# A change to a kernel

A Trainium2 kernel in raw Bass. Each change is traced through the code before it is run; then its result is given, and at the end why.

## The kernel

This version passes the check below. Parts that the changes do not touch are left out, as marked.

~~~python
import numpy as np
import concourse.bass as bass
from concourse import mybir
from contextlib import ExitStack
def build_block(nc, x, wq, wk, wv, wproj, q_w, k_w, sub_w, ffn_w, ffn_ws, ffn_xs, out):
    f32, f32r, bf16 = mybir.dt.float32, mybir.dt.float32r, mybir.dt.bfloat16
    i32, u8 = mybir.dt.int32, mybir.dt.uint8
    ALU, ACT, AX = mybir.AluOpType, mybir.ActivationFunctionType, mybir.AxisListType
    P = 128
    T, C = x.shape[0], x.shape[1]
    D = q_w.shape[0]
    H = wq.shape[1] // D
    NT = T // P
    KT = C // P
    NPAIR = NT // 2
    EPS = 1e-5
    SCALE = float(D) ** -0.5
    BIG = 1e30
    E4M3_MAX = 448.0
    ORDER = [3, 4, 2, 5, 1, 6, 0, 7]
    GROUPS = [sorted(ORDER[:4], reverse=True), sorted(ORDER[4:], reverse=True)]
    RANK = {i: (g, GROUPS[g].index(i)) for g in range(2) for i in GROUPS[g]}
    CHUNKS = [[(j, min(j + 4, i + 1)) for j in range(0, i + 1, 4)] for i in ORDER]
    CHUNK0 = [sum(len(c) for c in CHUNKS[:s]) for s in range(NT + 1)]
    CPH = CHUNK0[NT]
    WIDE = 4
    NEEDS = [max(ORDER[:s + 1]) // 2 + 1 for s in range(NT)]
    def past(eng, sem, count):
        if not isinstance(count, int) or count > 0:
            eng.wait_ge(sem, count)
    ctx = ExitStack()
    with ctx:
        def sb(name, shape, dt=f32):
            return ctx.enter_context(nc.sbuf_tensor(name, shape, dt))
        def pb(name, shape, dt=f32):
            return ctx.enter_context(nc.psum_tensor(name, shape, dt))
        def sem(name):
            return ctx.enter_context(nc.semaphore(name))
        ident = sb("ident", [P, P])
        ident_b = sb("ident_b", [P, P], bf16)
        minus_half = sb("minus_half", [P, NT])
        slopes = sb("slopes", [P, H])
        dist = sb("dist", [P, T])
        acc = sb("acc", [P, NT, C])
        xT_hi = sb("xT_hi", [P, KT, T], f32r)
        xT_lo = sb("xT_lo", [P, KT, T], f32r)
        w_raw = sb("w_raw", [P, 2, KT, 3 * D])
        w_hi = sb("w_hi", [P, 2, KT, 3 * D], f32r)
        w_lo = sb("w_lo", [P, 2, KT, 3 * D], f32r)
        wp_raw = sb("wp_raw", [P, 2, C])
        wp_hi = sb("wp_hi", [P, 2, C], f32r)
        wp_lo = sb("wp_lo", [P, 2, C], f32r)
        stage = sb("stage", [P, 2, 2, 3 * D])
        squares = sb("squares", [P, 2, 2 * D])
        qk_ms = sb("qk_ms", [P, 2, 4])
        qk_r = sb("qk_r", [P, 2, 4])
        qk_n = sb("qk_n", [P, 2, 2, 2, D])
        turned = sb("turned", [P, 2, 4 * P])
        qk_raw = sb("qk_raw", [P, 2, 4 * P])
        passed = [nc.dram_tensor(f"passed{b}", (P, 4 * P), f32, kind="Internal").ap() for b in range(2)]
        qT_hi = sb("qT_hi", [P, 2, T], f32r)
        qT_lo = sb("qT_lo", [P, 2, T], f32r)
        kT_hi = sb("kT_hi", [P, 2, T], f32r)
        kT_lo = sb("kT_lo", [P, 2, T], f32r)
        v_hi = sb("v_hi", [P, 2, NT, D], f32r)
        v_lo = sb("v_lo", [P, 2, NT, D], f32r)
        bias = sb("bias", [P, 2, T])
        probs = sb("probs", [P, 2, T])
        neg_max = sb("neg_max", [P, 2, NT])
        row_sum = sb("row_sum", [P, 2, 2, 4])
        pT_hi = [sb(f"pT_hi{g}", [P, WIDE, 4 * P], f32r) for g in range(2)]
        pT_lo = [sb(f"pT_lo{g}", [P, WIDE, 4 * P], f32r) for g in range(2)]
        pT_hi_far = [sb(f"pT_hi_far{g}", [P, GROUPS[g][0] + 1 - WIDE, 2 * P], f32r) for g in range(2)]
        pT_lo_far = [sb(f"pT_lo_far{g}", [P, GROUPS[g][0] + 1 - WIDE, 2 * P], f32r) for g in range(2)]
        yT_hi = sb("yT_hi", [P, 2, 4 * P], f32r)
        yT_lo = sb("yT_lo", [P, 2, 4 * P], f32r)
        y_raw = sb("y_raw", [P, 2, 4 * P])
        y_sq = sb("y_sq", [P, 4 * P])
        y_ms = sb("y_ms", [P, 2, 4])
        y_el2 = sb("y_el2", [P, 2, 4])
        y_r = sb("y_r", [P, 2, 4])
        q_col = sb("q_col", [P, 4])
        stats = sb("stats", [P, NT, 6])
        mean_var = sb("mean_var", [P, NT, 2])
        rstd = sb("rstd", [P, NT])
        xs_b = sb("xs_b", [P, 1], bf16)
        ffn_s = sb("ffn_s", [P, 4])
        w8 = sb("w8", [P, KT, C], mybir.dt.from_np(np.dtype("uint8")))
        wb = sb("wb", [P, KT, C], bf16)
        w8T = sb("w8T", [P, KT, C], bf16)
        xqT = sb("xqT", [P, KT, P], bf16)
        x_u = sb("x_u", [P, KT * P])
        x_m = sb("x_m", [P, KT * P])
        score_big = pb("score_big", [P, 1024])
        score_small = pb("score_small", [P, 512])
        pT_ps = [pb(f"pT_ps{b}", [P, 512]) for b in range(2)]
        yT_ps = pb("yT_ps", [P, 512])
        qkv_ps = pb("qkv_ps", [P, 512])
        misc = pb("misc", [P, 512])
        x_loaded = [sem(f"x_loaded{n}") for n in range(4)]
        small_loaded = sem("small_loaded")
        w8_loaded = sem("w8_loaded")
        w_loaded = [sem(f"w_loaded{b}") for b in range(2)]
        wp_loaded = [sem(f"wp_loaded{b}") for b in range(2)]
        w_split = sem("w_split")
        wp_split = sem("wp_split")
        const_ready = sem("const_ready")
        pool_step = sem("pool_step")
        dve_step = sem("dve_step")
        xn_ready = sem("xn_ready")
        xT_ready = sem("xT_ready")
        xT_hi_done = sem("xT_hi_done")
        xT_read = sem("xT_read")
        var_ready = sem("var_ready")
        rstd_ready = sem("rstd_ready")
        wb_ready = sem("wb_ready")
        w8T_ready = sem("w8T_ready")
        w8T_read = sem("w8T_read")
        ffn_scaled = sem("ffn_scaled")
        x_stepped = sem("x_stepped")
        x_clipped = sem("x_clipped")
        x_masked = sem("x_masked")
        x_step_ready = sem("x_step_ready")
        xq_ready = sem("xq_ready")
        ffn_ready = sem("ffn_ready")
        ffn_added = sem("ffn_added")
        qkv_ready = sem("qkv_ready")
        qkv_read = sem("qkv_read")
        qk_squared = sem("qk_squared")
        qk_meansq = sem("qk_meansq")
        qk_normed = sem("qk_normed")
        qk_summed = sem("qk_summed")
        qk_r_ready = sem("qk_r_ready")
        w_hi_done = sem("w_hi_done")
        wp_scaled = sem("wp_scaled")
        wp_hi_done = sem("wp_hi_done")
        wq_col_ready = sem("wq_col_ready")
        qkT_ready = sem("qkT_ready")
        qkT_hi_done = sem("qkT_hi_done")
        v_hi_done = sem("v_hi_done")
        v_split = sem("v_split")
        bias_ready = sem("bias_ready")
        scores_ready = sem("scores_ready")
        scores_masked = sem("scores_masked")
        probs_ready = sem("probs_ready")
        pT_ready = sem("pT_ready")
        pT_hi_done = sem("pT_hi_done")
        pT_split = sem("pT_split")
        yT_ready = sem("yT_ready")
        y_hi_done = sem("y_hi_done")
        y_squared = sem("y_squared")
        y_split = sem("y_split")
        y_copied = sem("y_copied")
        y_turned = sem("y_turned")
        y_summed = sem("y_summed")
        y_meaned = sem("y_meaned")
        el2_ready = sem("el2_ready")
        y_normed = sem("y_normed")
        proj_ready = sem("proj_ready")
        proj_added = sem("proj_added")
        blocks_turned = sem("blocks_turned")
        qk_put = sem("qk_put")
        qk_moved = sem("qk_moved")
        qk_split = sem("qk_split")
        stored = sem("stored")
        block = ctx.enter_context(nc.Block())
        wq_v = wq.rearrange("(k p) (h d) -> p k h d", p=P, d=D)
        wk_v = wk.rearrange("(k p) (h d) -> p k h d", p=P, d=D)
        wv_v = wv.rearrange("(k p) (h d) -> p k h d", p=P, d=D)
        wp_v = wproj.rearrange("(h p) c -> p h c", p=P)
        x_v = x.rearrange("(t p) c -> p t c", p=P)
        out_v = out.rearrange("(t p) c -> p t c", p=P)
        def over_heads(eng, body):
            body(0, 0, None, 0)
            body(1, 1, 0, 1)
            with eng.Fori(1, H // 2 - 1) as pair:
                body(pair * 2, 0, pair, None)
                body(pair * 2 + 1, 1, None, pair + 1)
            body(H - 2, 0, NT - 1, None)
            body(H - 1, 1, None, None)
        def scale_qk(eng, h, k):
            eng.tensor_tensor(
                qk_n[:, k % 2], stage_of(h, k)[:, :, 0:2 * D].rearrange("p t (a d) -> p t a d", d=D),
                qk_r[:, k % 2, :].rearrange("p (t a) -> p t a", a=2).unsqueeze(3).broadcast_to([P, 2, 2, D]),
                ALU.mult).then_inc(qk_normed, 1)
        w8T_ps = misc[:, :].bitcast(bf16)
        WARM_UP = 24
        KEEP_WARM = 10
        def qkv_bank(h, k):
            return yT_ps if isinstance(h, int) and k % 2 and (h == 0 or h == 1 and k <= 5) else qkv_ps
        def xT_bank(n):
            return (pT_ps[0][:, :], pT_ps[1][:, :], misc[:, :], score_small[:, :])[n]
        def first_ps(k):
            return (score_big[:, 0:4 * P], score_big[:, 4 * P:8 * P], misc[:, :], pT_ps[1][:, :])[k]
        def stage_of(h, k):
            if isinstance(h, int) and h == 0 and k >= 2:
                room = (turned if k == 2 else qk_raw)[:, :, :].rearrange("p b n -> p (b n)")
                return room[:, 0:6 * D].rearrange("p (t n) -> p t n", t=2)
            return stage[:, k % 2]
        def squares_of(h, k):
            if isinstance(h, int) and h == 0 and k % 2:
                return y_raw[:, 0, :].rearrange("p (t n) -> p t n", t=2)
            return squares[:, :, :]
        def bias_xn(t):
            return bias[:, t // 4, (t % 4) * C:(t % 4 + 1) * C]
        def is_last(h):
            return isinstance(h, int) and h == H - 1
        def is_first(h):
            return isinstance(h, int) and h == 0
        def has_head(h):
            return not (isinstance(h, int) and h >= H)
        def ss_ps(h, g):
            if is_last(h):
                return qkv_ps[:, :] if g == 0 else score_big[:, 4 * P:8 * P]
            return misc[:, :] if g == 0 else yT_ps[:, :]
        def proj_ps(h, g, half):
            if is_last(h):
                return (score_small[:, :], score_big[:, 0:4 * P], qkv_ps[:, :], misc[:, :])[2 * g + half]
            return (misc[:, :], yT_ps[:, :], qkv_ps[:, :], misc[:, :])[2 * g + half]
        def pT_at(near, far, g, a, b):
            return near[g][:, a:b, :] if b <= WIDE else far[g][:, a - WIDE:b - WIDE, :]
        def by_block(ap):
            return ap.rearrange("p (t a c) -> p t a c", t=2, a=4)
        def moved(k, which):
            return qk_raw[:, k % 2, :].rearrange("p (a t w c) -> p t w a c", a=4, t=2, w=2)[:, :, which]
        def score_at(i):
            w = (i + 1) * P
            if i < 4:
                return score_small, 0, [(0, w)]
            if w == 640:
                return score_big, 128, [(0, 384), (384, 640)]
            return score_big, 0, [(0, 512), (512, w)]
        @block.sync
        def _(sp):
            for n in range(4):
                quarter = slice(n * NT // 4, (n + 1) * NT // 4)
                sp.dma_start(acc[:, quarter, :], x_v[:, quarter, :]).then_inc(x_loaded[n], 16)
            def load_w(h, par):
                for n, w in enumerate((wq_v, wk_v, wv_v)):
                    sp.dma_start(w_raw[:, par, :, n * D:(n + 1) * D], w[:, :, h, :]).then_inc(w_loaded[par], 16)
            def load_wp(h, par):
                sp.dma_start(wp_raw[:, par, :], wp_v[:, h, :]).then_inc(wp_loaded[par], 16)
            def move_qk(h, k):
                m = NPAIR * (h - 1) + k
                sp.wait_ge(blocks_turned, m + 1)
                sp.nop(nofuse=True)
                past(sp, qk_moved, 64 * (m - 1))
                sp.nop(nofuse=True)
                sp.dma_start(passed[k % 2], turned[:, k % 2, :]).then_inc(qk_put, 16)
                sp.wait_ge(qk_put, 16 * (m + 1))
                sp.nop(nofuse=True)
                sp.wait_ge(qk_split, m + NPAIR - 1)
                sp.nop(nofuse=True)
                if isinstance(h, int) and h == 1 and k < 2:
                    sp.wait_ge(v_split, NPAIR)
                    sp.wait_ge(qk_normed, NPAIR)
                for b in range(4):
                    sp.dma_start(qk_raw[32 * b:32 * b + 32, k % 2, :].rearrange("i (a r) -> i a r", a=4),
                                 passed[k % 2].rearrange("(a i) (b r) -> b i a r", a=4, b=4)[b]).then_inc(qk_moved, 16)
            load_w(0, 0)
            load_w(1, 1)
            load_wp(0, 0)
            def head(h, par, tile, after):
                if has_head(h + 2):
                    sp.wait_ge(w_split, h + 1)
                    load_w(h + 2, par)
                if not is_last(h):
                    past(sp, wp_split, h)
                    load_wp(h + 1, 1 - par)
                    for k in range(NPAIR):
                        move_qk(h + 1, k)
            over_heads(sp, head)
            for g in range(2):
                for n, i in enumerate(GROUPS[g]):
                    if n % 2 == 0:
                        sp.wait_ge(proj_added, 4 * (H - 1) + 2 * g + n // 2 + 1)
                    sp.dma_start(out_v[:, i, :], acc[:, i, :]).then_inc(stored, 16)
            sp.wait_ge(stored, 16 * NT)
        @block.gpsimd
        def _(pool):
            steps = [0]
            def link(ins):
                steps[0] += 1
                ins.then_inc(pool_step, 1)
                pool.wait_ge(pool_step, steps[0])
            def then_x(ins, t, step):
                ins.then_inc(x_stepped, 1)
                pool.wait_ge(x_stepped, t * 3 + step)
                pool.nop(nofuse=True)
            pool.memset(minus_half[:, :], -0.5)
            link(pool.memset(ident[:, :], 0.0))
            pool.affine_select(out=ident[:, :], in_=ident[:, :], compare_op=ALU.not_equal, fill=1.0, base=0,
                               pattern=[[-1, P]], channel_multiplier=1).then_inc(const_ready, 1)
            pool.wait_ge(const_ready, 1)
            pool.tensor_copy(ident_b[:, :], ident[:, :]).then_inc(const_ready, 1)
            for h in range(H):
                pool.memset(slopes[:, h:h + 1], float(np.float32(2.0 ** (-0.5 * (h + 1)))))
            link(pool.iota(dist[:, :], pattern=[[-1, T]], base=T - P, channel_multiplier=1,
                           allow_small_or_imprecise_dtypes=True))
            pool.affine_select(out=dist[:, :], in_=dist[:, :], compare_op=ALU.is_ge, fill=BIG, base=T - P,
                               pattern=[[-1, T]], channel_multiplier=1).then_inc(const_ready, 1)
            for n in range(2):
                at = slice(n * NT // 2, (n + 1) * NT // 2)
                pool.wait_ge(var_ready, n + 1)
                pool.tensor_tensor(rstd[:, at], rstd[:, at], minus_half[:, at], ALU.pow).then_inc(rstd_ready, 1)
            def split_w(h, par):
                pool.wait_ge(w_loaded[par], 48 * (h // 2 + 1) if isinstance(h, int) else (h - par) * 24 + 48)
                past(pool, qkv_ready, (h - 1) * NT)
                pool.nop(nofuse=True)
                pool.tensor_copy(w_hi[:, par], w_raw[:, par]).then_inc(w_hi_done, 1)
                pool.wait_ge(w_hi_done, h + 1)
                pool.tensor_tensor(w_lo[:, par], w_raw[:, par], w_hi[:, par].bitcast(f32),
                                   ALU.subtract).then_inc(w_split, 1)
            def split_wp(h, par):
                pool.wait_ge(wp_loaded[par], 16 * (h // 2 + 1) if isinstance(h, int) else (h - par) * 8 + 16)
                past(pool, proj_ready, (h - 1) * 4)
                pool.nop(nofuse=True)
                pool.tensor_scalar(wp_raw[:, par], wp_raw[:, par], q_col[:, 3:4], None,
                                   ALU.mult).then_inc(wp_scaled, 1)
                pool.wait_ge(wp_scaled, h + 1)
                pool.nop(nofuse=True)
                pool.tensor_copy(wp_hi[:, par], wp_raw[:, par]).then_inc(wp_hi_done, 1)
                pool.wait_ge(wp_hi_done, h + 1)
                pool.tensor_tensor(wp_lo[:, par], wp_raw[:, par], wp_hi[:, par].bitcast(f32),
                                   ALU.subtract).then_inc(wp_split, 1)
            def norm_qk(h, k):
                n = NPAIR * h + k
                pool.wait_ge(qk_meansq, n + 1)
                pool.tensor_tensor(qk_r[:, k % 2, :], qk_ms[:, k % 2, :], minus_half[:, 0:4],
# ... lines 330 to 333 left out
                if isinstance(h, int) and h == 1 and k < 2:
                    pool.wait_ge(qkT_ready, NPAIR - 1 + k)
                else:
                    pool.wait_ge(blocks_turned, n - NPAIR - 1)
                scale_qk(pool, h, k)
            def split_v(h, par, k):
                n = NPAIR * h + k
                pool.wait_ge(qkv_read, 2 * n + 2)
                past(pool, yT_ready, 2 * (h - 1))
                pool.nop(nofuse=True)
                v = stage_of(h, k)[:, :, 2 * D:3 * D]
                pool.tensor_copy(v_hi[:, par, 2 * k:2 * k + 2, :], v).then_inc(v_hi_done, 1)
                pool.wait_ge(v_hi_done, n + 1)
                pool.nop(nofuse=True)
                pool.tensor_tensor(v_lo[:, par, 2 * k:2 * k + 2, :], v, v_hi[:, par, 2 * k:2 * k + 2, :].bitcast(f32),
                                   ALU.subtract).then_inc(v_split, 1)
            def clip_x(t):
                tokens = slice(t * P, (t + 1) * P) if isinstance(t, int) else bass.ds(t * P, P)
                flat = x_u[:, :].rearrange("p (k t) -> p k t", t=P)
                then_x(pool.tensor_tensor(flat, xT_hi[:, :, tokens].bitcast(f32), xT_lo[:, :, tokens].bitcast(f32), ALU.add), t, 1)
                then_x(pool.tensor_scalar(x_u[:, :], x_u[:, :], ffn_s[:, 1:2], 1.0, ALU.mult, ALU.mult), t, 2)
                pool.tensor_scalar(x_u[:, :], x_u[:, :], E4M3_MAX, -E4M3_MAX, ALU.min, ALU.max).then_inc(x_clipped, 1)
            def round_x(t):
                pool.wait_ge(x_step_ready, t + 1)
                past(pool, ffn_ready, t)
                pool.nop(nofuse=True)
                then_x(pool.tensor_tensor(x_u[:, :], x_u[:, :], x_m[:, :], ALU.add), t, 3)
                pool.tensor_tensor(xqT[:, :, :].rearrange("p k t -> p (k t)"), x_u[:, :], x_m[:, :],
                                   ALU.subtract).then_inc(xq_ready, 1)
            def norm_y(h, g):
                pool.wait_ge(y_meaned, 2 * h + g + 1)
                pool.tensor_tensor(y_r[:, g, :], y_ms[:, g, :], minus_half[:, 0:4], ALU.pow).then_inc(y_normed, 1)
# ... lines 366 to 371 left out
            norm_qk(0, 3)
            for k in range(NPAIR):
                split_v(0, 0, k)
            pool.wait_ge(small_loaded, 80)
# ... lines 376 to 407 left out
        def _(pe):
            def product(dst, a_hi, a_lo, b_hi, b_lo, start=True, stop=True):
                pe.matmul(dst, a_hi, b_hi, start=start, stop=False)
                pe.matmul(dst, a_hi, b_lo, start=False, stop=False)
                return pe.matmul(dst, a_lo, b_hi, start=False, stop=stop)
            def project(h, par, k):
                if k == 0:
                    pe.wait_ge(w_split, h + 1)
                past(pe, qkv_read, NT * h + k - (1 if isinstance(h, int) and (h == 0 or h == 1 and k <= 6) else 0))
                if k == 0 and not (isinstance(h, int) and h <= 2):
                    pe.wait_ge(proj_added, 4 * (h - 3) + 3)
                for kt in range(KT):
                    at = (slice(None), kt, slice(k * P, (k + 1) * P))
                    last = product(qkv_bank(h, k)[:, 0:3 * D], xT_hi[at], xT_lo[at], w_hi[:, par, kt], w_lo[:, par, kt],
                                   start=kt == 0, stop=kt == KT - 1)
                last.then_inc(qkv_ready, 1)
            def transpose_first(k):
                pe.wait_ge(qk_normed, k + 1)
                for a in range(2):
                    for t in range(2):
                        last = pe.transpose(first_ps(k)[:, (2 * a + t) * P:(2 * a + t + 1) * P],
                                            qk_n[:, k % 2, t, a, :], ident[:, :])
                last.then_inc(qkT_ready, 1)
            def score(h, par, s):
                i, n = ORDER[s], NT * h + s
                if s == 0 or NEEDS[s] > NEEDS[s - 1]:
                    pe.wait_ge(qk_split, NPAIR * h + NEEDS[s])
                past(pe, scores_masked, n - 1)
                ps, at, parts = score_at(i)
                q = (slice(None), par, slice(i * P, (i + 1) * P))
                for a, b in parts:
                    last = product(ps[:, at + a:at + b], qT_hi[q], qT_lo[q], kT_hi[:, par, a:b], kT_lo[:, par, a:b])
                last.then_inc(scores_ready, 1)
            def transpose_probs(h, s):
                pe.wait_ge(probs_ready, NT * h + s + 1)
                for k, (a, b) in enumerate(CHUNKS[s]):
                    c = CPH * h + CHUNK0[s] + k
                    ps = pT_ps[(CHUNK0[s] + k) % 2]
                    past(pe, pT_split, c - 1)
                    if is_first(h) and s == 1 and k == 0:
                        pe.wait_ge(qk_split, NPAIR)
                    for j in range(a, b):
                        last = pe.transpose(ps[:, (j - a) * P:(j - a + 1) * P],
                                            probs[:, s % 2, j * P:(j + 1) * P], ident[:, :])
                    last.then_inc(pT_ready, 1)
            def attend(h, par, g, half):
# ... lines 454 to 456 left out
                if half == 0:
                    pe.wait_ge(pT_split, CPH * h + CHUNK0[4 * (g + 1)])
                    pe.wait_ge(v_split, NPAIR * h + GROUPS[g][0] // 2 + 1)
                    past(pe, y_split, 2 * h + g)
                    if g == 0:
                        past(pe, y_squared, 2 * h)
                    if g == 0 and is_first(h):
                        pe.wait_ge(qkv_read, NT + 6)
# ... lines 465 to 510 left out
            def transpose_x(n):
                half, kt = n // KT, n % KT
                pe.wait_ge(xn_ready, 4 * half + 4)
                for t in range(4):
                    last = pe.transpose(xT_bank(n)[:, t * P:(t + 1) * P],
                                        bias_xn(4 * half + t)[:, kt * P:(kt + 1) * P], ident[:, :])
                last.then_inc(xT_ready, 1)
            def warm(count):
                for _ in range(count):
                    pe.matmul(score_big[:, 0:4 * P], ident_b[:, :], ident_b[:, :].unsqueeze(1).broadcast_to([P, 4, P]),
                              start=True, stop=True)
            def transpose_w8():
                pe.wait_ge(wb_ready, 1)
                pe.wait_ge(qk_split, NPAIR)
                for o in range(KT):
                    for i in range(KT):
                        last = pe.transpose(w8T_ps[:, (i * KT + o) * P:(i * KT + o + 1) * P],
                                            wb[:, o, i * P:(i + 1) * P], ident_b[:, :])
                last.then_inc(w8T_ready, 1)
            def ffn(h, t):
                pe.wait_ge(xq_ready, t + 1)
                pe.wait_ge(y_split, 2 * h)
                for kt in range(KT):
                    last = pe.matmul(yT_ps[:, 0:C], xqT[:, kt, :], w8T[:, kt, :], start=kt == 0, stop=kt == KT - 1)
                last.then_inc(ffn_ready, 1)
# ... lines 536 to 572 left out
                        if not last:
                            project(h + 1, 1 - par, 2)
                        if not first:
                            attend(h - 1, 1 - par, 1, 1)
                    if s == 2:
                        if not first:
                            project_out(h - 1, 1 - par, 0, 0)
                        if not last:
                            project(h + 1, 1 - par, 4)
                    if s == 3:
                        if tile is not None:
                            ffn(h, tile)
                        if not last:
                            project(h + 1, 1 - par, 5)
                        if tile is not None:
                            pe.wait_ge(ffn_added, tile + 1)
                        if not first:
                            project_out(h - 1, 1 - par, 0, 1)
                    if s == 4:
                        if not last:
                            project(h + 1, 1 - par, 6)
                        if not first:
                            turn_y(h - 1, 1)
                    if s == 5:
                        attend(h, par, 0, 0)
                        if not last:
                            project(h + 1, 1 - par, 7)
                    if s == 6:
                        attend(h, par, 0, 1)
                        if not first:
                            project_out(h - 1, 1 - par, 1, 0)
                    if s == 7 and not first:
                        project_out(h - 1, 1 - par, 1, 1)
                    transpose_probs(h, s)
                    if s == 7 and first:
                        transpose_w8()
                    if s == 7 and has_head(h + 2):
                        project(h + 2, par, 0)
            over_heads(pe, head)
            turn_y(H - 1, 0)
            project_out(H - 1, 1, 0, 0)
            project_out(H - 1, 1, 0, 1)
            attend(H - 1, 1, 1, 0)
            attend(H - 1, 1, 1, 1)
            turn_y(H - 1, 1)
            project_out(H - 1, 1, 1, 0)
            project_out(H - 1, 1, 1, 1)
        @block.scalar
        def _(act):
            def copy_qkv(h, k):
                n, pair = NT * h + k, NPAIR * h + k // 2
                act.wait_ge(qkv_ready, n + 1)
                if k % 2 == 0 and not is_first(h):
                    last = k // 2 + 1 if isinstance(h, int) and h == 1 and k <= 2 else pair - 1
                    act.wait_ge(v_split, last)
                    act.wait_ge(qk_normed, last)
                act.activation(stage_of(h, k // 2)[:, k % 2, :], qkv_bank(h, k)[:, 0:3 * D], ACT.Copy).then_inc(qkv_read, 1)
            def square_qk(h, k):
                n = NPAIR * h + k
                act.wait_ge(qkv_read, 2 * n + 2)
                past(act, qk_meansq, n - (1 if is_first(h) else 0))
                act.activation(squares_of(h, k), stage_of(h, k)[:, :, 0:2 * D], ACT.Square).then_inc(qk_squared, 1)
            def first_hi(k):
                act.wait_ge(qkT_ready, k + 1)
                at = slice(2 * k * P, (2 * k + 2) * P)
                act.activation(qT_hi[:, 0, at], first_ps(k)[:, 0:2 * P], ACT.Copy, scale=q_col[:, 2:3])
                act.activation(kT_hi[:, 0, at], first_ps(k)[:, 2 * P:4 * P], ACT.Copy).then_inc(qkT_hi_done, 1)
            def qk_hi(h, par, k):
                act.wait_ge(qk_moved, 64 * (NPAIR * (h - 1) + k + 1))
                at = slice(2 * k * P, (2 * k + 2) * P)
                act.activation(by_block(qT_hi[:, par, at]), moved(k, 0), ACT.Copy, scale=q_col[:, 2:3])
                act.activation(by_block(kT_hi[:, par, at]), moved(k, 1), ACT.Copy).then_inc(qkT_hi_done, 1)
            def exps(h, par, s):
                i, n = ORDER[s], NT * h + s
                g, r = RANK[i]
                act.wait_ge(scores_masked, n + 1)
                act.activation(probs[:, s % 2, 0:(i + 1) * P], probs[:, s % 2, 0:(i + 1) * P], ACT.Exp,
                               bias=neg_max[:, par, s:s + 1], scale=-1.0,
                               accum_out=row_sum[:, par, g, r:r + 1]).then_inc(probs_ready, 1)
            def probs_hi(h, s):
                g, r = RANK[ORDER[s]]
                for k, (a, b) in enumerate(CHUNKS[s]):
                    act.wait_ge(pT_ready, CPH * h + CHUNK0[s] + k + 1)
                    act.activation(pT_at(pT_hi, pT_hi_far, g, a, b)[:, :, r * P:(r + 1) * P],
                                   pT_ps[(CHUNK0[s] + k) % 2][:, 0:(b - a) * P].rearrange("p (j t) -> p j t", t=P),
                                   ACT.Copy).then_inc(pT_hi_done, 1)
            def y_out(h, g):
                act.wait_ge(yT_ready, 2 * h + g + 1)
                act.activation(y_raw[:, g, :], yT_ps[:, :], ACT.Copy).then_inc(y_copied, 1)
                act.activation(yT_hi[:, g, :], yT_ps[:, :], ACT.Copy).then_inc(y_hi_done, 1)
            def square_y(h, g):
                act.wait_ge(y_turned, 2 * h + g + 1)
                past(act, y_summed, 2 * h + g)
                act.activation(y_sq[:, :], ss_ps(h, g), ACT.Square).then_inc(y_squared, 1)
            def make_bias(h, par):
                past(act, scores_masked, NT * (h - 1))
                act.activation(bias[:, par, :], dist[:, :], ACT.Copy, scale=slopes[:, bass.ds(h, 1)]
                               ).then_inc(bias_ready, 1)
            act.dma_start(q_col[:, 0:1], q_w).then_inc(small_loaded, 16)
            act.dma_start(q_col[:, 1:2], k_w).then_inc(small_loaded, 16)
            act.dma_start(q_col[:, 3:4], sub_w).then_inc(small_loaded, 16)
            act.dma_start(xs_b[:, :], ffn_xs.broadcast_to([P, 1])).then_inc(small_loaded, 16)
            act.dma_start(ffn_s[:, 2:3], ffn_ws.broadcast_to([P, 1])).then_inc(small_loaded, 16)
            act.dma_start(w8[:, :, :], ffn_w.rearrange("(k p) i -> p k i", p=P)).then_inc(w8_loaded, 16)
            act.wait_ge(w_loaded[0], 48)
            act.activation(w_hi[:, 0], w_raw[:, 0], ACT.Copy).then_inc(w_hi_done, 1)
            def round_xT(n):
                half, kt = n // KT, n % KT
                act.wait_ge(xT_ready, n + 1)
                act.activation(xT_hi[:, kt, half * 512:(half + 1) * 512], xT_bank(n),
                               ACT.Copy).then_inc(xT_hi_done, 1)
            round_xT(0)
            round_xT(1)
            act.wait_ge(const_ready, 3)
            copy_qkv(0, 0)
            copy_qkv(0, 1)
            square_qk(0, 0)
            round_xT(2)
            round_xT(3)
            copy_qkv(0, 2)
            copy_qkv(0, 3)
            square_qk(0, 1)
            copy_qkv(0, 4)
            copy_qkv(0, 5)
            square_qk(0, 2)
            copy_qkv(0, 6)
            act.wait_ge(wq_col_ready, 1)
            first_hi(0)
            copy_qkv(0, 7)
            square_qk(0, 3)
            first_hi(1)
            make_bias(0, 0)
            copy_qkv(1, 0)
            first_hi(2)
            copy_qkv(1, 1)
            exps(0, 0, 0)
            first_hi(3)
# ... lines 710 to 739 left out
                            copy_qkv(h + 1, 3)
                            square_qk(h + 1, 1)
                    if s == 3:
                        if not last:
                            copy_qkv(h + 1, 4)
                        exps(h, par, 3)
                        probs_hi(h, 2)
                        if not last:
                            copy_qkv(h + 1, 5)
                            square_qk(h + 1, 2)
                    if s == 4:
                        probs_hi(h, 3)
                        exps(h, par, 4)
                        if not last:
                            qk_hi(h + 1, 1 - par, 0)
                            copy_qkv(h + 1, 6)
                    if s == 5:
                        if not first:
                            square_y(h - 1, 1)
                        exps(h, par, 5)
                        probs_hi(h, 4)
                        if not last:
                            qk_hi(h + 1, 1 - par, 1)
                            copy_qkv(h + 1, 7)
                            square_qk(h + 1, 3)
                    if s == 6:
                        probs_hi(h, 5)
                        exps(h, par, 6)
                        if not last:
                            make_bias(h + 1, 1 - par)
                    if s == 7:
                        probs_hi(h, 6)
                        exps(h, par, 7)
                        if first:
                            act.wait_ge(wb_ready, 1)
                        y_out(h, 0)
                        if not last:
                            qk_hi(h + 1, 1 - par, 2)
                        if first:
                            act.wait_ge(w8T_ready, 1)
                            act.activation(w8T[:, :, :].rearrange("p k o -> p (k o)"), w8T_ps[:, 0:KT * C],
                                           ACT.Copy).then_inc(w8T_read, 1)
            over_heads(act, head)
            probs_hi(H - 1, NT - 1)
            square_y(H - 1, 0)
            y_out(H - 1, 1)
            square_y(H - 1, 1)
        @block.vector
        def _(dve):
            steps = [0]
            def link(ins):
                steps[0] += 1
                ins.then_inc(dve_step, 1)
                dve.wait_ge(dve_step, steps[0])
            def mean_squares(h, k):
                n = NPAIR * h + k
                dve.wait_ge(qk_squared, n + 1)
                past(dve, qk_normed, n - 1)
                dve.tensor_reduce(qk_ms[:, k % 2, :], squares_of(h, k).rearrange("p t (a d) -> p (t a) d", d=D),
                                  AX.X, ALU.add).then_inc(qk_summed, 1)
                dve.wait_ge(qk_summed, n + 1)
                dve.tensor_scalar(qk_ms[:, k % 2, :], qk_ms[:, k % 2, :], 1.0 / D, EPS,
                                  ALU.mult, ALU.add).then_inc(qk_meansq, 1)
            def turn_blocks(h, k):
                m = NPAIR * (h - 1) + k
                dve.wait_ge(qk_normed, m + NPAIR + 1)
                if isinstance(h, int) and h == 1 and k < 2:
                    dve.wait_ge(v_split, NPAIR - 1)
                past(dve, qk_put, 16 * (m - 1))
                dve.nop(nofuse=True)
                dve.transpose(turned[:, k % 2, :].rearrange("p (b n c) -> p b n c", b=4, n=4),
                              qk_n[:, k % 2].rearrange("p t a (b c) -> p b (t a) c", b=4)).then_inc(blocks_turned, 1)
            def first_lo(k):
                dve.wait_ge(qkT_hi_done, k + 1)
                at = slice(2 * k * P, (2 * k + 2) * P)
                dve.scalar_tensor_tensor(qT_lo[:, 0, at], first_ps(k)[:, 0:2 * P], q_col[:, 2:3],
                                         qT_hi[:, 0, at].bitcast(f32), ALU.mult, ALU.subtract)
                dve.tensor_tensor(kT_lo[:, 0, at], first_ps(k)[:, 2 * P:4 * P], kT_hi[:, 0, at].bitcast(f32),
                                  ALU.subtract).then_inc(qk_split, 1)
            def qk_lo(h, par, k):
                dve.wait_ge(qkT_hi_done, NPAIR * h + k + 1)
                at = slice(2 * k * P, (2 * k + 2) * P)
                for t in range(2):
                    dve.scalar_tensor_tensor(by_block(qT_lo[:, par, at])[:, t], moved(k, 0)[:, t], q_col[:, 2:3],
                                             by_block(qT_hi[:, par, at].bitcast(f32))[:, t], ALU.mult, ALU.subtract)
                dve.tensor_tensor(by_block(kT_lo[:, par, at]), moved(k, 1), by_block(kT_hi[:, par, at].bitcast(f32)),
                                  ALU.subtract).then_inc(qk_split, 1)
            def mask(h, par, s):
                i, n = ORDER[s], NT * h + s
                ps, at, _ = score_at(i)
                w = (i + 1) * P
                dve.wait_ge(scores_ready, n + 1)
                if s == 0:
                    dve.wait_ge(bias_ready, h + 1)
                s2, h2 = (s - 2, h) if s >= 2 else (s - 2 + NT, h - 1)
                past(dve, pT_ready, CPH * h2 + CHUNK0[s2 + 1])
                dve.nop(nofuse=True)
                dve.tensor_tensor_reduce(out=probs[:, s % 2, 0:w], in0=ps[:, at:at + w],
                                         in1=bias[:, par, (NT - 1 - i) * P:(NT - 1 - i) * P + w],
                                         scale=1.0, scalar=3.0e38, op0=ALU.add, op1=ALU.min,
                                         accum_out=neg_max[:, par, s:s + 1]).then_inc(scores_masked, 1)
            def probs_lo(h, s):
                g, r = RANK[ORDER[s]]
                for k, (a, b) in enumerate(CHUNKS[s]):
                    dve.wait_ge(pT_hi_done, CPH * h + CHUNK0[s] + k + 1)
                    dve.tensor_tensor(pT_at(pT_lo, pT_lo_far, g, a, b)[:, :, r * P:(r + 1) * P],
                                      pT_ps[(CHUNK0[s] + k) % 2][:, 0:(b - a) * P].rearrange("p (j t) -> p j t", t=P),
                                      pT_at(pT_hi, pT_hi_far, g, a, b)[:, :, r * P:(r + 1) * P].bitcast(f32),
                                      ALU.subtract).then_inc(pT_split, 1)
            def y_lo(h, g):
                dve.wait_ge(y_hi_done, 2 * h + g + 1)
                dve.tensor_tensor(yT_lo[:, g, :], yT_ps[:, :], yT_hi[:, g, :].bitcast(f32),
                                  ALU.subtract).then_inc(y_split, 1)
            def y_mean(h, par, g):
                dve.scalar_tensor_tensor(y_el2[:, g, :], row_sum[:, par, g, :], EPS, row_sum[:, par, g, :],
                                         ALU.mult, ALU.mult).then_inc(el2_ready, 1)
                dve.wait_ge(y_squared, 2 * h + g + 1)
                dve.tensor_reduce(y_ms[:, g, :], y_sq[:, :].rearrange("p (r d) -> p r d", d=D),
                                  AX.X, ALU.add).then_inc(y_summed, 1)
                dve.wait_ge(el2_ready, 2 * h + g + 1)
                dve.wait_ge(y_summed, 2 * h + g + 1)
                dve.scalar_tensor_tensor(y_ms[:, g, :], y_ms[:, g, :], 1.0 / D, y_el2[:, g, :],
                                         ALU.mult, ALU.add).then_inc(y_meaned, 1)
            def add_out(h, g, half):
                dve.wait_ge(proj_ready, 4 * h + 2 * g + half + 1)
                dve.wait_ge(y_normed, 2 * h + g + 1)
                for r in (2 * half, 2 * half + 1):
                    t = GROUPS[g][r]
                    last = dve.scalar_tensor_tensor(acc[:, t, :], proj_ps(h, g, half)[:, (r % 2) * C:(r % 2 + 1) * C],
                                                    y_r[:, g, r:r + 1], acc[:, t, :], ALU.mult, ALU.add)
                last.then_inc(proj_added, 1)
            def tiles_of(half):
                return range(half * NT // 2, (half + 1) * NT // 2)
            def moments(half):
                for t in tiles_of(half):
                    if t % 2 == 0:
                        dve.wait_ge(x_loaded[t // 2], 16)
                    last = dve.bn_stats(stats[:, t, :], acc[:, t, :])
                link(last)
            def variances(half):
                for t in tiles_of(half):
                    last = dve.bn_aggr(mean_var[:, t, :], stats[:, t, :])
                link(last)
                at = slice(tiles_of(half)[0], tiles_of(half)[-1] + 1)
                dve.tensor_scalar(rstd[:, at], mean_var[:, at, 1], EPS, None, ALU.add).then_inc(var_ready, 1)
            def normed(half):
                dve.wait_ge(rstd_ready, half + 1)
                for t in tiles_of(half):
                    dve.tensor_scalar(bias_xn(t), acc[:, t, :], mean_var[:, t, 0:1], rstd[:, t:t + 1],
                                      ALU.subtract, ALU.mult).then_inc(xn_ready, 1)
            def split_xT(n):
                half, kt = n // KT, n % KT
                at = slice(half * 512, (half + 1) * 512)
                dve.wait_ge(xT_hi_done, n + 1)
                dve.tensor_tensor(xT_lo[:, kt, at], xT_bank(n), xT_hi[:, kt, at].bitcast(f32),
                                  ALU.subtract).then_inc(xT_read, 1)
            def step_of_x(t):
                dve.wait_ge(x_clipped, t + 1)
                dve.tensor_scalar(x_m[:, :].bitcast(i32), x_u[:, :].bitcast(i32), 0x7F800000, None,
                                  ALU.bitwise_and).then_inc(x_masked, 1)
                dve.wait_ge(x_masked, t + 1)
                dve.tensor_scalar(x_m[:, :], x_m[:, :], 2.0 ** -6, 1.5 * 2.0 ** 20, ALU.max,
                                  ALU.mult).then_inc(x_step_ready, 1)
            code, sign, mag = y_raw[:, 0, :].bitcast(i32), y_raw[:, 0, :], y_raw[:, 1, :]
            wide = wb[:, :, :].rearrange("p k i -> p (k i)")
            def decode_w8(s):
                if s == 0:
                    dve.wait_ge(w8_loaded, 16)
                    dve.wait_ge(qk_meansq, NPAIR)
                    link(dve.tensor_copy(code, w8[:, :, :].rearrange("p k i -> p (k i)")))
                if s == 1:
# ... lines 911 to 922 left out
            def norm_first(k):
                dve.wait_ge(qk_r_ready, k + 1)
                past(dve, qkT_ready, k - 1)
                scale_qk(dve, 0, k)
            moments(0)
# ... lines 928 to 954 left out
            def add_ffn(t):
                dve.wait_ge(ffn_ready, t + 1)
                rows = acc[:, t, :] if isinstance(t, int) else acc[:, bass.ds(t, 1), :].rearrange("p t c -> p (t c)")
                dve.scalar_tensor_tensor(rows, yT_ps[:, 0:C], ffn_s[:, 3:4], rows, ALU.mult, ALU.add
                                         ).then_inc(ffn_added, 1)
            def head(h, par, tile, after):
                first, last = is_first(h), is_last(h)
                for s in range(NT):
# ... lines 963 to 988 left out
                    if s == 3:
# ... lines 990 to 993 left out
                        if tile is not None:
                            dve.wait_ge(ffn_added, tile + 1)
                            dve.nop(nofuse=True)
                        if not first:
                            add_out(h - 1, 0, 0)
# ... lines 999 to 1049 left out
def kernel(L0_attn_x, L0_attn_Wq, L0_attn_Wk, L0_attn_Wv, L0_attn_Wproj, L0_attn_q_rms_w, L0_attn_k_rms_w,
# ... lines 1051 to 1065 left out
    for name, a in shaped.items():
        a = np.ascontiguousarray(a)
        arrays["in_" + name] = a
        aps[name] = nc.dram_tensor("in_" + name, a.shape, mybir.dt.from_np(a.dtype), kind="ExternalInput").ap()
    rows, cols = shaped["x"].shape
    out = nc.dram_tensor("out", (rows, cols), mybir.dt.float32, kind="ExternalOutput").ap()
# ... lines 1072 to 1075 left out
~~~

## The check

Each version is built for the chip and then run in the instruction-level simulator with its race detector on. The run must end, and the outputs must be finite and agree with the reference within bounds. A version can fail by a data race, a semaphore race, a deadlock, NaN or inf, wrong values, a read of memory that it has not written, or a refusal by the build. The simulator fills memory that was never written with NaN and refuses most reads of bytes that still belong to an earlier tile. The race detector takes semaphore waits and drains, with what follows from them, as order. Queue order serves between TensorE's matmuls and transposes, except in the row-tile case below; on another engine it does not order a compute instruction's write after an earlier compute instruction's read, whatever the distance. It also counts as data races, when nothing orders them, two engines on one PSUM bank and 32-partition quadrant, reads included; two matmuls from different row tiles of one tiling mode into one bank and quadrant; and two Pool instructions in which different Q7 cores both read or both write the same 16 partitions, the cores being counted from each operand's start partition. A wait on an engine's compute instruction covers its earlier compute instructions. Most reads of SBUF or PSUM bytes last written under another tensor's name are refused, padding included.

## Change 1, to the kernel above

~~~diff
--- before.py
+++ after.py
@@ -57,7 +57,6 @@
         qk_n = sb("qk_n", [P, 2, 2, 2, D])
         turned = sb("turned", [P, 2, 4 * P])
         qk_raw = sb("qk_raw", [P, 2, 4 * P])
-        passed = [nc.dram_tensor(f"passed{b}", (P, 4 * P), f32, kind="Internal").ap() for b in range(2)]
         qT_hi = sb("qT_hi", [P, 2, T], f32r)
         qT_lo = sb("qT_lo", [P, 2, T], f32r)
         kT_hi = sb("kT_hi", [P, 2, T], f32r)
@@ -159,8 +158,7 @@
         proj_ready = sem("proj_ready")
         proj_added = sem("proj_added")
         blocks_turned = sem("blocks_turned")
-        qk_put = sem("qk_put")
-        qk_moved = sem("qk_moved")
+        qk_moved = [sem(f"qk_moved{b}") for b in range(2)]
         qk_split = sem("qk_split")
         stored = sem("stored")
         block = ctx.enter_context(nc.Block())
@@ -244,19 +242,15 @@
                 m = NPAIR * (h - 1) + k
                 sp.wait_ge(blocks_turned, m + 1)
                 sp.nop(nofuse=True)
-                past(sp, qk_moved, 64 * (m - 1))
-                sp.nop(nofuse=True)
-                sp.dma_start(passed[k % 2], turned[:, k % 2, :]).then_inc(qk_put, 16)
-                sp.wait_ge(qk_put, 16 * (m + 1))
-                sp.nop(nofuse=True)
                 sp.wait_ge(qk_split, m + NPAIR - 1)
                 sp.nop(nofuse=True)
                 if isinstance(h, int) and h == 1 and k < 2:
                     sp.wait_ge(v_split, NPAIR)
                     sp.wait_ge(qk_normed, NPAIR)
-                for b in range(4):
-                    sp.dma_start(qk_raw[32 * b:32 * b + 32, k % 2, :].rearrange("i (a r) -> i a r", a=4),
-                                 passed[k % 2].rearrange("(a i) (b r) -> b i a r", a=4, b=4)[b]).then_inc(qk_moved, 16)
+                for a in range(4):
+                    for b in range(4):
+                        sp.dma_start(qk_raw[32 * b:32 * b + 32, k % 2, a * P:(a + 1) * P],
+                                     turned[32 * a:32 * a + 32, k % 2, b * P:(b + 1) * P]).then_inc(qk_moved[k % 2], 16)
             load_w(0, 0)
             load_w(1, 1)
             load_wp(0, 0)
@@ -638,7 +632,7 @@
                 act.activation(qT_hi[:, 0, at], first_ps(k)[:, 0:2 * P], ACT.Copy, scale=q_col[:, 2:3])
                 act.activation(kT_hi[:, 0, at], first_ps(k)[:, 2 * P:4 * P], ACT.Copy).then_inc(qkT_hi_done, 1)
             def qk_hi(h, par, k):
-                act.wait_ge(qk_moved, 64 * (NPAIR * (h - 1) + k + 1))
+                act.wait_ge(qk_moved[k % 2], 256 * (2 * (h - 1) + k // 2 + 1))
                 at = slice(2 * k * P, (2 * k + 2) * P)
                 act.activation(by_block(qT_hi[:, par, at]), moved(k, 0), ACT.Copy, scale=q_col[:, 2:3])
                 act.activation(by_block(kT_hi[:, par, at]), moved(k, 1), ACT.Copy).then_inc(qkT_hi_done, 1)
@@ -805,7 +799,7 @@
                 dve.wait_ge(qk_normed, m + NPAIR + 1)
                 if isinstance(h, int) and h == 1 and k < 2:
                     dve.wait_ge(v_split, NPAIR - 1)
-                past(dve, qk_put, 16 * (m - 1))
+                past(dve, qk_moved[k % 2], 256 * (2 * (h - 1) + k // 2))
                 dve.nop(nofuse=True)
                 dve.transpose(turned[:, k % 2, :].rearrange("p (b n c) -> p b n c", b=4, n=4),
                               qk_n[:, k % 2].rearrange("p t a (b c) -> p b (t a) c", b=4)).then_inc(blocks_turned, 1)
~~~

### Trace

**Step 1. Hunks.**
1. Removes the DRAM tensors `passed0/1`.
2. Removes `qk_put`; `qk_moved` becomes two semaphores, one per slot `k % 2`.
3. `move_qk` loses `past(sp, qk_moved, 64 * (m - 1))`, the DMA `turned -> passed` and `wait_ge(qk_put, 16 * (m + 1))`. Four DRAM-to-SBUF DMAs become sixteen SBUF-to-SBUF DMAs of [32, 128] fp32 from `turned` to `qk_raw`, each adding 16 to `qk_moved[k % 2]`.
4. `qk_hi` waits on `qk_moved[k % 2] >= 256 * (2 * (h - 1) + k // 2 + 1)`.
5. `turn_blocks` waits on `qk_moved[k % 2] >= 256 * (2 * (h - 1) + k // 2)` in place of `qk_put`.

The bodies of `head` on several engines are partly left out, so the places of `turn_blocks`, `qk_lo` and `qk_hi(·, 3)` are not seen. `ORDER` has 8 entries, so NT = 8, NPAIR = 4, m = 4(h−1)+k. H is not printed; `slopes` uses 2^(−0.5(h+1)), which suggests 16.

**Step 2. Is the data layout the same?**
Old: `passed.rearrange("(a i) (b r) -> b i a r")[b]` goes to `qk_raw[32b+i, slot, a*128+r]`. So `qk_raw[32b+i, a*128+r] = turned[32a+i, b*128+r]`.
New: destination `qk_raw[32b:32b+32, slot, a*P:(a+1)*P]`, source `turned[32a:32a+32, slot, b*P:(b+1)*P]`. For a=1, b=2: partitions 32–63, columns 256–383 land on partitions 64–95, columns 128–255. This is the same mapping. The sixteen blocks cover all 128 × 512 elements once, with no overlap.

**Step 3. Are the operands legal?**
Both sides are SBUF, fp32, no cast and no transpose. The Trainium skill, "DMA: Bandwidth & Descriptors", lists plain copies for SP and discusses SBUF↔SBUF transfers. Partitions come from dim 0 on both sides, and each row is 512 contiguous bytes. Each side has 32 partitions, so k = 16 engines. The source `turned[:, k % 2]` is written under that name by `dve.transpose`, and `sp.wait_ge(blocks_turned, m + 1)` still stands before the DMAs.

**Step 4. Counts in `qk_hi`.**
One move adds 16 × 16 = 256 to its slot's semaphore.
- m=0 (h=1,k=0): slot 0 reaches 256; wait 256·1.
- m=1 (h=1,k=1): slot 1 reaches 256; wait 256·(0+0+1).
- m=2: slot 0 reaches 512; wait 256·2.
- m=3: slot 1 reaches 512; wait 256·2.
- m=4 (h=2,k=0): slot 0 reaches 768; wait 256·3.
- Last, h=15,k=3 if H=16: slot 1 has 30 moves, 7680; wait 256·(28+1+1) = 7680.

The counts match. Each value is the full total of all moves issued so far on that slot, provided the next move of the slot is not yet in flight.

**Step 5. Can two moves of one slot be in flight together (semaphore race)?**
The same page warns that a wait on a shared semaphore can be filled by a later DMA's increments. The removed `past(sp, qk_moved, 64 * (m - 1))` kept move m behind move m−2. Two remaining lines replace it.
- `sp.wait_ge(blocks_turned, m + 1)`: `turn_blocks` m itself waits for `qk_moved[k % 2] >= 256 * (2(h−1) + k//2)`. For m=2 that is 256, all of move 0. For m=4 it is 512, moves 0 and 2. So move m is issued after move m−2 has landed in full.
- `sp.wait_ge(qk_split, m + NPAIR - 1)`: `first_lo` gives `qk_split` 1..4 and `qk_lo` of index m′ gives 4+m′+1. The value m+3 means m′ = m−2. `qk_lo(m−2)` waits on `qkT_hi_done >= NPAIR*h + k + 1`, which `qk_hi(m−2)` raises after its wait on `qk_moved`. So the ScalarE wait for move m−2 has passed before any increment of move m exists.

The VectorE wait in `turn_blocks` m also passes before `blocks_turned` reaches m+1, hence before move m's increments. Both waiters see only the exact full count. The sixteen DMAs inside a move are never waited on singly.

**Step 6. Overwrite of `turned` while DMAs still read it.**
Earlier `qk_put >= 16(m−1)` covered the read by put m−2. The readers are now the sixteen DMAs of move m−2. The new wait is their full completion count, as in step 5. For m=0 and m=1 with h=1 an int, the count is 0 and `past` skips; no earlier move exists, and `dve.wait_ge(v_split, NPAIR - 1)` still guards head 0's use of `turned` as stage. Does `turn_blocks` get an int h=1? `over_heads` calls `body(0, ...)` with an int, so h+1 = 1 is an int. In the `Fori` loop h ≥ 2, the counts are positive register expressions of the same kind as the old `16 * (m - 1)`.

**Step 7. Overwrite of `qk_raw`.**
Readers of slot k%2 are `qk_hi(m−2)` and `qk_lo(m−2)`. `qk_split >= m+3` comes from the last instruction of `qk_lo(m−2)`, covering its earlier ones and, through `qkT_hi_done`, ScalarE's two copies. For m=0, 1, `qk_raw` served as `stage_of(0, 3)`; `v_split >= NPAIR` and `qk_normed >= NPAIR` are kept. `square_qk(0,3)` is covered because `qk_normed` 4 follows `qk_meansq`, which follows `qk_squared`. Write after write against move m−2 is ordered by step 5. `qk_lo` m reads after `qkT_hi_done`, thus after the landing.

**Step 8. Deadlock?**
`turn_blocks` m now needs move m−2 complete, where the old code needed only put m−2. Move m−2 needs `blocks_turned >= m−1` and `qk_split >= m+1`, that is `qk_lo(m−4)` on VectorE. If `qk_lo(m−4)` stood after `turn_blocks(m)` in VectorE's order, this would be a cycle. In the old code, put m−2 was issued before the wait `qk_split >= m+1`, so the passing version proves only that `qk_lo(m−5)` precedes `turn_blocks(m)`. The question is open by one step.

The printed ScalarE order narrows it. `qk_hi(h+1, 0..2)` stand at s = 4, 5, 7. `square_qk(h+1, 1..3)` stand at s = 2, 3, 5, and `turn_blocks(h+1, k)` needs `qk_normed`, which follows that square. `qk_lo(m−4)` is the same k one head earlier.
- k=0: `qk_lo(h, 0)` must precede `score(h, 0)`, which waits for `qk_split >= 4h + 2`, and so `mask(h, 0)`.
- NEEDS = [2,3,3,3,3,4,4,4]: `qk_lo(h,0..1)` precede `mask(h,0)`, `qk_lo(h,2)` precedes `mask(h,1)`, `qk_lo(h,3)` precedes `mask(h,5)`.
- `turn_blocks(h+1,3)` needs `square_qk(h+1,3)`, which follows `exps(h,5)`, which needs `mask(h,5)`. So `qk_lo(h,3)` is earlier.
- `turn_blocks(h+1,2)` follows `exps(h,3)` in the same way, so `qk_lo(h,2)` is earlier.
- k=1: the square at s=2 follows `copy_qkv(h+1,3)`; the lines before it are left out.
- k=0, 1: placing `qk_lo(h,0..1)` after `turn_blocks(h+1,·)` is unlikely, as `qk_hi(h,0..1)` ran at s=4, 5 of head h−1 and `project(h+1, 0)` comes only at s=7.

For head 1, move 0 waits on `v_split >= 4` and `qk_normed >= 4`, head-0 events on Pool and VectorE; `turn_blocks(1,2)` already needs `qk_normed >= 7`. `split_v(0,0,k)` is printed in the Pool prologue after `norm_qk(0,3)`, with waits only on `qkv_read`. No cycle appears.

**Step 9. Semaphore size.**
The peak rises from 64·60 = 3840 to 7680 if H = 16. The Trainium skill does not say how wide a semaphore is. One semaphore is removed and one added, so the count is unchanged.

**Step 10. Weighing.**
Layout, counts and buffer guards hold. The riskiest new access is `dve.transpose` into `turned` against the DMAs of move m−2, closed by `past(dve, qk_moved[k % 2], 256 * (2 * (h - 1) + k // 2))`. The shared-semaphore risk is closed by `qk_split >= m + NPAIR - 1`. What remains is a semaphore value limit at 7680 and the unseen VectorE order. The forecast is a pass.

Verdict before the run: it passes the check (chance of passing: 77 in 100).

### Result

The version passed the check. It also gave the right result on a Trainium2 chip.

## Why change 1 passed

A near version failed with a semaphore race:

~~~text
SemaphoreRace: Activation (I-3062) waits for semaphore $167 qk_moved >= 256, which can be met by SP (I-74) (incremented it to 16), SP (I-75) (incremented it to 32), SP (I-76) (incremented it to 48), SP (I-77) (incremented it to 64), SP (I-78) (incremented it to 80), SP (I-79) (incremented it to 96), SP (I-80) (incremented it to 112), SP (I-81) (incremented it to 128), SP (I-82) (incremented it to 144), SP (I-83) (incremented it to 160), SP (I-84) (incremented it to 176), SP (I-85) (incremented it to 192), SP (I-86) (incremented it to 208), SP (I-87) (incremented it to 224), SP (I-88) (incremented it to 240), SP (I-89) (incremented it to 256) and also by SP (I-77) (incremented it to 64), SP ( [cut]
~~~

From that version to this one:

~~~diff
--- before.py
+++ after.py
@@ -159,5 +159,5 @@
         proj_added = sem("proj_added")
         blocks_turned = sem("blocks_turned")
-        qk_moved = sem("qk_moved")
+        qk_moved = [sem(f"qk_moved{b}") for b in range(2)]
         qk_split = sem("qk_split")
         stored = sem("stored")
@@ -251,5 +251,5 @@
                     for b in range(4):
                         sp.dma_start(qk_raw[32 * b:32 * b + 32, k % 2, a * P:(a + 1) * P],
-                                     turned[32 * a:32 * a + 32, k % 2, b * P:(b + 1) * P]).then_inc(qk_moved, 16)
+                                     turned[32 * a:32 * a + 32, k % 2, b * P:(b + 1) * P]).then_inc(qk_moved[k % 2], 16)
             load_w(0, 0)
             load_w(1, 1)
@@ -633,5 +633,5 @@
                 act.activation(kT_hi[:, 0, at], first_ps(k)[:, 2 * P:4 * P], ACT.Copy).then_inc(qkT_hi_done, 1)
             def qk_hi(h, par, k):
-                act.wait_ge(qk_moved, 256 * (NPAIR * (h - 1) + k + 1))
+                act.wait_ge(qk_moved[k % 2], 256 * (2 * (h - 1) + k // 2 + 1))
                 at = slice(2 * k * P, (2 * k + 2) * P)
                 act.activation(by_block(qT_hi[:, par, at]), moved(k, 0), ACT.Copy, scale=q_col[:, 2:3])
@@ -800,5 +800,5 @@
                 if isinstance(h, int) and h == 1 and k < 2:
                     dve.wait_ge(v_split, NPAIR - 1)
-                past(dve, qk_moved, 256 * (m - 1))
+                past(dve, qk_moved[k % 2], 256 * (2 * (h - 1) + k // 2))
                 dve.nop(nofuse=True)
                 dve.transpose(turned[:, k % 2, :].rearrange("p (b n c) -> p b n c", b=4, n=4),
~~~

The weak place is `qk_hi`'s read of `qk_raw` after sixteen DMAs. The Trainium skill, "DMA: Bandwidth & Descriptors", gives the rule: two DMAs in flight on one semaphore can fill each other's count, so each in-flight slot needs its own.

Moves 0 and 1 can be in flight together. Move 1 waits for `blocks_turned >= 2`, `qk_split >= 4`, `v_split` and `qk_normed`, and `turn_blocks` for m=1 has count 0, which `past` skips. With one `qk_moved`, the near version's `act.wait_ge(qk_moved, 256 * (NPAIR * (h - 1) + k + 1))` at m=0 is the message's `qk_moved >= 256`. I-74 to I-89 are likely move 0's sixteen increments; the second set is cut and likely includes move 1's.

`then_inc(qk_moved[k % 2], 16)` separates neighbouring moves. On one slot, `sp.wait_ge(qk_split, m + NPAIR - 1)` holds move m until `qk_lo` and `qk_hi` of m−2 are done, and `blocks_turned >= m + 1` follows VectorE's wait for move m−2. Each wait therefore sees an exact total: 256, 512, 768.

The original kernel also shared one `qk_moved`. It was likely protected by `sp.wait_ge(qk_put, 16 * (m + 1))` between moves: by that page, a completion increment lands after its DMA engine's earlier writes.

The trace in hindsight. Step 5 decided it: `qk_split >= m + NPAIR - 1` and `blocks_turned >= m + 1` keep two moves of one slot apart. It took the split per slot as given and did not test moves 0 and 1 overlapping, the near version's fault.

Step 8, "with waits only on `qkv_read`", is false: `split_v` also waits `v_hi_done >= n + 1`, raised by its own copy, so no cycle follows.

Steps 4 and 9 guessed H = 16; steps 7 and 8 rested partly on left-out lines. The pass settles the deadlock doubt, and the right result on the chip settles that the semaphore peak fits at this H.

To carry over. When a change removes a blocking wait between consecutive DMA batches of a double buffer, check whether neighbouring batches can be in flight on one semaphore. If they can, and nothing orders the later batch's increments after the earlier batch's or after the waits on them, give each slot its own semaphore. The increments of a slot's next batch must come after every wait on the earlier count, or after the increments which that wait counted.
